# Query and first-chunk phase: completion tracking for block loads that the Vector engine transposes

A Trainium2 kernel in raw Bass, reviewed for correctness before it was run.

## The reference

~~~python
import numpy as np
import jax
import jax.numpy as jnp
def _softmax(x, axis=-1):
    return jax.nn.softmax(x, axis=axis)
def _gelu(x):
    return jax.nn.gelu(x, approximate=True)
def _silu(x):
    return jax.nn.silu(x)
def _sigmoid(x):
    return jax.nn.sigmoid(x)
def _layernorm(x, axis=-1, eps=1e-05):
    m = jnp.mean(x, axis=axis, keepdims=True)
    v = jnp.var(x, axis=axis, keepdims=True)
    return (x - m) / jnp.sqrt(v + eps)
def _scatter_add(tgt, idx, src, axis=0):
    return tgt.at[idx].add(src)
def _segment_sum(src, seg, n):
    return jax.ops.segment_sum(src, seg, n)
kernel_name = 'mk_perceiver_d1_seqx_r2_32679e'
def setup_inputs(seed: int=0):
    np.random.seed(seed)
    _w = jnp.asarray
    def _rec_inputs():
        import jax
        import jax.numpy as jnp
        _rk = jax.random.key(seed)
        x = -0.0002928 + 1 * jax.random.normal(jax.random.fold_in(_rk, 1), (8, 128, 512), jnp.float32)
        _lenS = 128 - jax.random.randint(jax.random.fold_in(_rk, 7), (8,), 0, max(1, 128 // 4) + 1, jnp.int32)
        _lenS2 = 2048 - jax.random.randint(jax.random.fold_in(_rk, 8), (8,), 0, max(1, 2048 // 4) + 1, jnp.int32)
        _ctx_1024P = jax.random.normal(jax.random.fold_in(_rk, 11), (8, 16, 512), jnp.float32)
        _ctx_1024c = jax.random.dirichlet(jax.random.fold_in(_rk, 511), 0.3 * jnp.ones((16,), jnp.float32), (8, 2048))
        _ctx_1024t = jnp.einsum('bsk,bkd->bsd', _ctx_1024c, _ctx_1024P)
        _ctx_1024t = _ctx_1024t * jax.lax.rsqrt(jnp.mean(jnp.square(_ctx_1024t)) + 1e-12) * 0.953939
        ctx_1024 = 4.13588e-05 + 0.999923 * (_ctx_1024t + 0.3 * jax.random.normal(jax.random.fold_in(_rk, 611), (8, 2048, 512), jnp.float32))
        return (x, ctx_1024)
    x, ctx_1024 = _rec_inputs()
    def _L0_xattn_setup():
        import jax, jax.numpy as jnp
        import numpy as np
        FEATURE_DIM = 512
        NUM_HEADS = 16
        HEAD_DIM = FEATURE_DIM // NUM_HEADS
        key = jax.random.key(seed)
        ks = jax.random.split(key, 11)
        B, SQ, SKV, D = (4, 512, 1024, FEATURE_DIM)
        s = 1.0 / np.sqrt(D)
        return {'query': jax.random.normal(ks[0], (B, SQ, D), jnp.float32), 'key': jax.random.normal(ks[1], (B, SKV, D), jnp.float32), 'value': jax.random.normal(ks[2], (B, SKV, D), jnp.float32), 'wq': jax.random.normal(ks[3], (D, D), jnp.float32) * s, 'bq': jnp.zeros((D,), jnp.float32), 'wk': jax.random.normal(ks[4], (D, D), jnp.float32) * s, 'bk': jnp.zeros((D,), jnp.float32), 'wv': jax.random.normal(ks[5], (D, D), jnp.float32) * s, 'bv': jnp.zeros((D,), jnp.float32), 'wo': jax.random.normal(ks[6], (D, D), jnp.float32) * s, 'bo': jnp.zeros((D,), jnp.float32)}
    _L0_xattn_all = _L0_xattn_setup()
    _L0_xattn_in = {k: v for k, v in _L0_xattn_all.items() if k in ('wq', 'bq', 'wk', 'bk', 'wv', 'bv', 'wo', 'bo')}
    del _L0_xattn_all
    def _L0_attn_setup():
        import jax, jax.numpy as jnp
        import numpy as np
        D_MODEL = 512
        NUM_HEADS = 16
        D_HEAD = D_MODEL // NUM_HEADS
        LAMBDA_INIT = 0.8
        EPS = 1e-05
        B, N = (4, 512)
        key = jax.random.key(seed)
        ks = jax.random.split(key, 10)
        w_scale = 1.0 / np.sqrt(D_MODEL)
        d2 = 2 * D_HEAD * NUM_HEADS
        return {'X': jax.random.normal(ks[0], (B, N, D_MODEL), jnp.float32), 'Wq': jax.random.normal(ks[1], (d2, D_MODEL), jnp.float32) * w_scale, 'Wk': jax.random.normal(ks[2], (d2, D_MODEL), jnp.float32) * w_scale, 'Wv': jax.random.normal(ks[3], (d2, D_MODEL), jnp.float32) * w_scale, 'Wo': jax.random.normal(ks[4], (D_MODEL, d2), jnp.float32) * w_scale, 'lq1': jax.random.normal(ks[5], (NUM_HEADS, D_HEAD), jnp.float32), 'lk1': jax.random.normal(ks[6], (NUM_HEADS, D_HEAD), jnp.float32), 'lq2': jax.random.normal(ks[7], (NUM_HEADS, D_HEAD), jnp.float32), 'lk2': jax.random.normal(ks[8], (NUM_HEADS, D_HEAD), jnp.float32), 'rms_scale': jnp.ones((2 * D_HEAD,), jnp.float32)}
    _L0_attn_all = _L0_attn_setup()
    _L0_attn_in = {k: v for k, v in _L0_attn_all.items() if k in ('Wq', 'Wk', 'Wv', 'Wo', 'lq1', 'lk1', 'lq2', 'lk2', 'rms_scale')}
    del _L0_attn_all
    def _L0_ffn_setup():
        import jax, jax.numpy as jnp
        import numpy as np
        THRESHOLD = 0.1
        key = jax.random.key(seed)
        k1, k2, k3 = jax.random.split(key, 3)
        B, S, D, E = (4, 2048, 512, 8)
        inputs = jax.random.normal(k1, (B, S, D), dtype=jnp.float32)
        gate_w = jax.random.normal(k2, (D, E), dtype=jnp.float32) * 0.02
        gate_b = jnp.zeros((E,), dtype=jnp.float32)
        expert_w = jax.random.normal(k3, (E, D, D), dtype=jnp.float32) * 0.02
        expert_b = jnp.zeros((E, D), dtype=jnp.float32)
        return {'inputs': inputs, 'gate_w': gate_w, 'gate_b': gate_b, 'expert_w': expert_w, 'expert_b': expert_b}
    _L0_ffn_all = _L0_ffn_setup()
    _L0_ffn_in = {k: v for k, v in _L0_ffn_all.items() if k in ('gate_w', 'gate_b', 'expert_w', 'expert_b')}
    del _L0_ffn_all
    return {'x': x, 'ctx_1024': ctx_1024, 'L0_xattn_wq': _L0_xattn_in['wq'], 'L0_xattn_bq': _L0_xattn_in['bq'], 'L0_xattn_wk': _L0_xattn_in['wk'], 'L0_xattn_bk': _L0_xattn_in['bk'], 'L0_xattn_wv': _L0_xattn_in['wv'], 'L0_xattn_bv': _L0_xattn_in['bv'], 'L0_xattn_wo': _L0_xattn_in['wo'], 'L0_xattn_bo': _L0_xattn_in['bo'], 'L0_attn_Wq': _L0_attn_in['Wq'], 'L0_attn_Wk': _L0_attn_in['Wk'], 'L0_attn_Wv': _L0_attn_in['Wv'], 'L0_attn_Wo': _L0_attn_in['Wo'], 'L0_attn_lq1': _L0_attn_in['lq1'], 'L0_attn_lk1': _L0_attn_in['lk1'], 'L0_attn_lq2': _L0_attn_in['lq2'], 'L0_attn_lk2': _L0_attn_in['lk2'], 'L0_attn_rms_scale': _L0_attn_in['rms_scale'], 'L0_ffn_gate_w': _L0_ffn_in['gate_w'], 'L0_ffn_gate_b': _L0_ffn_in['gate_b'], 'L0_ffn_expert_w': _L0_ffn_in['expert_w'], 'L0_ffn_expert_b': _L0_ffn_in['expert_b']}
def reference(x, ctx_1024, L0_xattn_wq, L0_xattn_bq, L0_xattn_wk, L0_xattn_bk, L0_xattn_wv, L0_xattn_bv, L0_xattn_wo, L0_xattn_bo, L0_attn_Wq, L0_attn_Wk, L0_attn_Wv, L0_attn_Wo, L0_attn_lq1, L0_attn_lk1, L0_attn_lq2, L0_attn_lk2, L0_attn_rms_scale, L0_ffn_gate_w, L0_ffn_gate_b, L0_ffn_expert_w, L0_ffn_expert_b):
    import jax
    import jax.numpy as jnp
    def _L0_xattn_ref(query, key, value, wq, bq, wk, bk, wv, bv, wo, bo):
        import jax, jax.numpy as jnp
        import numpy as np
        FEATURE_DIM = 512
        NUM_HEADS = 16
        HEAD_DIM = FEATURE_DIM // NUM_HEADS
        B, SQ, D = query.shape
        H, HD = (NUM_HEADS, HEAD_DIM)
        q = (query @ wq.T + bq).reshape(B, SQ, H, HD).transpose(0, 2, 1, 3)
        k = (key @ wk.T + bk).reshape(B, -1, H, HD).transpose(0, 2, 1, 3)
        v = (value @ wv.T + bv).reshape(B, -1, H, HD).transpose(0, 2, 1, 3)
        scores = jnp.einsum('bhqd,bhkd->bhqk', q, k) / jnp.sqrt(jnp.asarray(HD, q.dtype))
        attn = jax.nn.softmax(scores, axis=-1)
        ctx = jnp.einsum('bhqk,bhkd->bhqd', attn, v)
        ctx = ctx.transpose(0, 2, 1, 3).reshape(B, SQ, D)
        return ctx @ wo.T + bo
    def _L0_attn_ref(X, Wq, Wk, Wv, Wo, lq1, lk1, lq2, lk2, rms_scale):
        import jax, jax.numpy as jnp
        import numpy as np
        D_MODEL = 512
        NUM_HEADS = 16
        D_HEAD = D_MODEL // NUM_HEADS
        LAMBDA_INIT = 0.8
        EPS = 1e-05
        B, N = (4, 512)
        b, n, _ = X.shape
        H, dh = (NUM_HEADS, D_HEAD)
        def proj(W):
            return (X @ W.T).reshape(b, n, H, 2 * dh).transpose(0, 2, 1, 3)
        Q, K, V = (proj(Wq), proj(Wk), proj(Wv))
        Q1, Q2 = jnp.split(Q, 2, axis=-1)
        K1, K2 = jnp.split(K, 2, axis=-1)
        lam = jnp.exp(jnp.sum(lq1 * lk1, axis=-1)) - jnp.exp(jnp.sum(lq2 * lk2, axis=-1)) + LAMBDA_INIT
        lam = lam[None, :, None, None]
        scaling = 1.0 / np.sqrt(dh)
        causal = jnp.tril(jnp.ones((n, n), bool))
        A1 = jnp.where(causal, jnp.einsum('bhnd,bhmd->bhnm', Q1, K1) * scaling, -jnp.inf)
        A2 = jnp.where(causal, jnp.einsum('bhnd,bhmd->bhnm', Q2, K2) * scaling, -jnp.inf)
        attn = jax.nn.softmax(A1, axis=-1) - lam * jax.nn.softmax(A2, axis=-1)
        O = jnp.einsum('bhnm,bhmd->bhnd', attn, V)
        rms = jnp.sqrt(jnp.mean(O * O, axis=-1, keepdims=True) + EPS)
        O = O / rms * rms_scale * (1.0 - LAMBDA_INIT)
        Oc = O.transpose(0, 2, 1, 3).reshape(b, n, H * 2 * dh)
        return Oc @ Wo.T
    def _L0_ffn_ref(inputs, gate_w, gate_b, expert_w, expert_b):
        import jax, jax.numpy as jnp
        import numpy as np
        THRESHOLD = 0.1
        d = inputs.shape[-1]
        x = inputs.reshape(-1, d)
        gate_logits = jax.nn.softmax(x @ gate_w + gate_b, axis=-1)
        selected = (gate_logits >= THRESHOLD).astype(x.dtype)
        weights = gate_logits * selected
        wsum = jnp.sum(weights, axis=-1, keepdims=True)
        weights = weights / jnp.where(wsum == 0, jnp.ones_like(wsum), wsum)
        E = expert_w.shape[0]
        out = jnp.zeros((x.shape[0], expert_w.shape[-1]), dtype=x.dtype)
        for e in range(E):
            out = out + weights[:, e:e + 1] * (x @ expert_w[e] + expert_b[e])
        return out.reshape(*inputs.shape[:-1], out.shape[-1])
    x = x + _L0_xattn_ref(_layernorm(x, axis=-1), ctx_1024, ctx_1024, L0_xattn_wq, L0_xattn_bq, L0_xattn_wk, L0_xattn_bk, L0_xattn_wv, L0_xattn_bv, L0_xattn_wo, L0_xattn_bo)
    x = x + _L0_attn_ref(_layernorm(x, axis=-1), L0_attn_Wq, L0_attn_Wk, L0_attn_Wv, L0_attn_Wo, L0_attn_lq1, L0_attn_lk1, L0_attn_lq2, L0_attn_lk2, L0_attn_rms_scale)
    x = x + _L0_ffn_ref(_layernorm(x, axis=-1), L0_ffn_gate_w, L0_ffn_gate_b, L0_ffn_expert_w, L0_ffn_expert_b)
    return x
_drawn_inputs = setup_inputs
def setup_inputs(seed=0):
    import zlib
    import numpy as np
    out = dict(_drawn_inputs(seed))
    spreads = {'L0_xattn_bq': (0.0, 0.356),
     'L0_xattn_bk': (0.0, 0.8),
     'L0_xattn_bv': (0.0, 0.1),
     'L0_xattn_bo': (0.0, 0.1),
     'L0_attn_rms_scale': (1.0, 0.2),
     'L0_ffn_gate_b': (0.0, 0.1),
     'L0_ffn_expert_b': (0.0, 0.1)}
    factors = {}
    for name, (base, spread) in spreads.items():
        noise = np.random.default_rng([zlib.crc32(name.encode()), seed]).standard_normal(out[name].shape)
        drawn = base * np.exp(spread * noise) if base else spread * noise
        out[name] = jnp.asarray(drawn.astype(out[name].dtype))
    for name, factor in factors.items():
        out[name] = (out[name] * factor).astype(out[name].dtype)
    return out
~~~

## The kernel before

This version failed with a semaphore race:

~~~text
SemaphoreRace: DVE (I-660) waits for semaphore $129 a_block_in >= 320, which can be met by SP (I-104) (incremented it to 272), SP (I-105) (incremented it to 288), SP (I-106) (incremented it to 304), SP (I-107) (incremented it to 320) and also by SP (I-133) (incremented it to 720), SP (I-134) (incremented it to 736), SP (I-135) (incremented it to 752), SP (I-136) (incremented it to 768): on hardware the wait may pass after either.
~~~

Parts that the change does not touch are left out, as marked.

~~~python
from contextlib import ExitStack
import numpy as np
import concourse.bass as bass
from concourse import mybir
F32 = mybir.dt.float32
F32R = mybir.dt.float32r
BF16 = mybir.dt.bfloat16
ALU = mybir.AluOpType
ACT = mybir.ActivationFunctionType
AX = mybir.AxisListType
RMAX = bass.bass_isa.ReduceOp.max
P = 128
B = 8
D = 512
KD = D // P
KV = 2048
NB = KV // P
HD = 32
G = D // P
HG = P // HD
TOK = B * P
EPS = 1e-5
SCALE = float(1.0 / np.sqrt(np.float32(HD)))
HEADS = 16
W2 = 2 * HD * HEADS
KB = W2 // P
LAMBDA_INIT = 0.8
NE = 8
THRESHOLD = 0.1
MASKED = 3.0e38
# ... lines 31 to 44 left out
class Shared:
    def __init__(self, nc, ctx):
        def sem(name):
            return ctx.enter_context(nc.semaphore(name))
        self.ident = ctx.enter_context(nc.sbuf_tensor("ident", [P, P], F32))
        self.o_st = ctx.enter_context(nc.sbuf_tensor("b_o", [P, 2, P], F32))
        base = nc.sbuf_base
        ctx.enter_context(nc.sbuf_tensor("arena", [P, 2 * KD * KV], F32))
        side = nc.sbuf_base
        ctx.enter_context(nc.sbuf_tensor("side", [P, KD * KV], F32))
        def at(start, name, *shape, dt=F32, origin=base):
            return nc.alloc_sbuf_tensor_at(name, [P, *shape], dt, offset=origin + 4 * start)[(slice(None),) * (len(shape) + 1)]
        QUARTER = KD * KV // 2
        assert QUARTER == B * D == KD * W2 == 2 * KD * D == KD * TOK
        self.w_sb = [at(2 * QUARTER + (i + 1) * KD * D, f"w_sb{i}", KD, D) for i in range(3)]
        self.cT = [at(i * QUARTER, f"cT{i}", 2, KD, 512, dt=F32R) for i in range(2)]
        self.v = at(2 * QUARTER, "v_sb", NB * D)
        self.x1 = at(0, "x1", B, D)
        self.o_sb = at(QUARTER, "o_sb", G, B, P)
        self.x1T = [at((2 + i) * QUARTER, f"x1T{i}", KD, TOK, dt=F32R) for i in range(2)]
        self.Wo = at(QUARTER, "Wo_sb", KD, W2)
        self.q2 = at(QUARTER, "e_q2", 2, KB // 2, P)
        self.oT = [at(QUARTER + (1 + i) * W2, f"e_oT{i}", KB, P, dt=F32R) for i in range(2)]
        self.zT = at(QUARTER + 3 * W2, "f_zT", TOK)
        self.bias = at(QUARTER, "f_eb", D)
        self.gateT = at(QUARTER + D, "f_gateT", 2, P)
        self.gate = at(QUARTER + D + 2 * P, "f_gate", B, 32)
        self.wkT = [at(i * KD * D, f"wkT{i}", KD, D, dt=F32R, origin=side) for i in range(2)]
        self.wvT = [at((2 + i) * KD * D, f"wvT{i}", KD, D, dt=F32R, origin=side) for i in range(2)]
        self.wo = at(0, "wo_sb", KD, D, origin=side)
        self.woT = [at((2 + i) * KD * D, f"woT{i}", KD, D, dt=F32R, origin=side) for i in range(2)]
        self.v2 = at(0, "v2", B, W2, origin=side)
        self.experts = at(0, "experts_sb", 2, KD, D, origin=side)
        self.q_out = [sem(f"q_out{i}") for i in range(4)]
        self.hi_done = sem("b_hi_done")
        self.split_done = sem("b_split_done")
        self.k_done = sem("b_k_done")
        self.v_done = sem("b_v_done")
        self.o_out = [sem(f"o_out{i}") for i in range(2)]
        self.cin_in = [sem(f"cin_in{i}") for i in range(2)]
        self.raw_in = [sem(f"raw_in{i}") for i in range(2)]
        self.x_in = sem("x_in")
        self.wo_in = sem("wo_in")
        self.wo_full = sem("wo_full")
        self.wo_hi = sem("wo_hi")
        self.wo_lo = sem("wo_lo")
        self.o_in = [sem(f"o_in{i}") for i in range(2)]
        self.wqk_in = [sem(f"wqk_in{i}") for i in range(2)]
        self.Wo_in = sem("Wo_in_s")
        self.expert_in = [sem(f"expert_in{i}") for i in range(2)]
class Norm:
    def __init__(self, nc, ctx, name, parts=((0, B),)):
        self.nc = nc
        self.parts = parts
        self.stats = ctx.enter_context(nc.sbuf_tensor(f"{name}_stats", [P, B, 6], F32))
        self.mv = ctx.enter_context(nc.sbuf_tensor(f"{name}_mv", [P, B, 2], F32))
        self.veps = ctx.enter_context(nc.sbuf_tensor(f"{name}_veps", [P, B], F32))
        self.root = ctx.enter_context(nc.sbuf_tensor(f"{name}_root", [P, B], F32))
        self.rstd = ctx.enter_context(nc.sbuf_tensor(f"{name}_rstd", [P, B], F32))
        self.tmp = ctx.enter_context(nc.sbuf_tensor(f"{name}_tmp", [P, B], F32))
        self.step = ctx.enter_context(nc.semaphore(f"{name}_step"))
        self.root_ready = ctx.enter_context(nc.semaphore(f"{name}_root_ready"))
    def first_step(self, part):
        return sum(2 * (t1 - t0) + 6 for t0, t1 in self.parts[:part])
    def stats_of(self, x, t):
        self.nc.vector.bn_stats(self.stats[:, t, :], x).then_inc(self.step, 1)
    def tile_stats(self, x, t):
        self.stats_of(x[:, t, :], t)
    def vector(self, dve, part=0):
        nc = self.nc
        t0, t1 = self.parts[part]
        cols = slice(t0, t1)
        n = self.first_step(part)
        for t in range(t0, t1):
            n += 1
            dve.wait_ge(self.step, n)
            nc.vector.bn_aggr(self.mv[:, t, :], self.stats[:, t, :]).then_inc(self.step, 1)
        n += t1 - t0
        dve.wait_ge(self.step, n)
        nc.vector.tensor_scalar(self.veps[:, cols], self.mv[:, cols, 1], EPS, None, ALU.add).then_inc(self.step, 1)
        dve.wait_ge(self.root_ready, part + 1)
        nc.vector.reciprocal(self.rstd[:, cols], self.root[:, cols]).then_inc(self.step, 1)
        dve.wait_ge(self.step, n + 2)
        nc.vector.tensor_tensor(self.tmp[:, cols], self.rstd[:, cols], self.rstd[:, cols],
                                ALU.mult).then_inc(self.step, 1)
        dve.wait_ge(self.step, n + 3)
        nc.vector.tensor_tensor(self.tmp[:, cols], self.tmp[:, cols], self.veps[:, cols],
                                ALU.mult).then_inc(self.step, 1)
        dve.wait_ge(self.step, n + 4)
        nc.vector.tensor_scalar(self.tmp[:, cols], self.tmp[:, cols], -0.5, 1.5, ALU.mult,
                                ALU.add).then_inc(self.step, 1)
        dve.wait_ge(self.step, n + 5)
        nc.vector.tensor_tensor(self.rstd[:, cols], self.rstd[:, cols], self.tmp[:, cols],
                                ALU.mult).then_inc(self.step, 1)
    def done(self, dve, part=0):
        dve.wait_ge(self.step, self.first_step(part + 1))
    def scalar(self, act, part=0):
        t0, t1 = self.parts[part]
        act.wait_ge(self.step, self.first_step(part + 1) - 5)
        self.nc.scalar.activation(self.root[:, t0:t1], self.veps[:, t0:t1], ACT.Sqrt).then_inc(self.root_ready, 1)
    def apply(self, x, out, t):
        return self.nc.vector.tensor_scalar(out, x, self.mv[:, t, 0:1], self.rstd[:, t:t + 1],
                                            ALU.subtract, ALU.mult)
def key_place(b, g, c):
    return (g * 4 + c if b % 2 == 0 else c * 4 + g) * 512
def context_place(a, p, n):
    h, kk = divmod(n, 2)
    return a[:, p % 2, 2 * kk:2 * kk + 2, h * 2 * P:(h + 1) * 2 * P]
def load_blocks(sp, rows, out, done):
    blocks = rows.rearrange("(t j) (i c) -> i j t c", j=32, i=4)
    for i in range(4):
        sp.dma_start(out[32 * i:32 * i + 32, :].rearrange("j (t c) -> j t c", c=32), blocks[i]).then_inc(done, 16)
def chunk_columns(ctx_in, p, k):
    return ctx_in[p // 4, (p % 4) * 512:(p % 4 + 1) * 512, k * P:(k + 1) * P]
def two(ps):
    return ps[:, :].rearrange("p (k t) -> p k t", k=2)
def queries_and_first_chunk(nc, x, ctx_in, w, q_d, cin, kT, shared):
    with ExitStack() as ctx:
        def sb(name, shape, dt=F32):
            return ctx.enter_context(nc.sbuf_tensor(name, shape, dt))
        def sem(name):
            return ctx.enter_context(nc.semaphore(name))
        ident, w_sb, wkT, wvT, cT, v = shared.ident, shared.w_sb, shared.wkT, shared.wvT, shared.cT, shared.v
        cin_in = shared.cin_in
        bq = sb("a_bq", [P, KD])
        bk = sb("a_bk", [P, KD])
        wqT = [sb(f"a_wqT{i}", [P, KD, D], F32R) for i in range(2)]
        xT = [sb(f"a_xT{i}", [P, KD, TOK], F32R) for i in range(2)]
        q_st = sb("a_q", [P, 4, 512])
        bank = [ctx.enter_context(nc.psum_tensor(f"a_ps{i}", [P, 512], F32)) for i in range(8)]
        norm = Norm(nc, ctx, "a_norm")
        const = sem("a_const")
        block_in = sem("a_block_in")
        turned = sem("a_turned")
        x_in = [sem(f"a_x_in{i}") for i in range(2)]
        b_in = sem("a_b_in")
        w_in = [sem(f"a_w_in{i}") for i in range(3)]
        full = sem("a_full")
        w_hi = sem("a_w_hi")
        w_lo = sem("a_w_lo")
        x_hi = sem("a_x_hi")
        x_lo = sem("a_x_lo")
        normed = sem("a_normed")
        q_done = sem("a_q_done")
        q_out = shared.q_out
        weights = ((w["wk"], wkT), (w["wv"], wvT), (w["wq"], wqT))
        order = ([("w", 0, k) for k in range(KD)] + [("c", 0, n) for n in range(4)]
                 + [("k", 0, j) for j in range(G)] + [("v", 0, 0), ("v", 0, 1), ("x", 0, 0), ("x", 0, 1), ("v", 0, 2),
                    ("x", 0, 2), ("x", 0, 3), ("v", 0, 3),
                    ("q", 0, 0), ("x", 1, 0), ("x", 1, 1), ("q", 0, 1), ("x", 1, 2), ("x", 1, 3),
                    ("q", 0, 2), ("q", 0, 3)] + [("q", 1, g) for g in range(G)])
        place = {u: i for i, u in enumerate(order)}
        blocks = [("w", 1, k) for k in range(KD)] + [("w", 2, k) for k in range(KD)] + [("c", 1, k) for k in range(KD)]
        ahead = {("k", 0, 2): blocks[0:2], ("k", 0, 3): blocks[2:4], ("v", 0, 2): blocks[4:6], ("v", 0, 3): blocks[6:8],
                 ("q", 0, 1): blocks[8:10], ("q", 0, 2): blocks[10:12]}
        parts = kT[:, :].rearrange("p (g c d) -> p g c d", g=G, c=4)
        xs = [parts[:, t // 2, 1 + t % 2, :] for t in range(B)]
        RING = len(bank)
        block = ctx.enter_context(nc.Block())
        def counted(kind, i, j):
            return order_of[kind].index((kind, i, j)) + 1
        order_of = {kind: [u for u in order if u[0] == kind] for kind in "wcxkvq"}
        for kind, i, j in blocks:
            order_of[kind].append((kind, i, j))
        def turned_place(u):
            return q_st[:, blocks.index(u) % 4, :]
        def split_place(a, u):
            kind, i, j = u
            return weights[i][1][a][:, j, :] if kind == "w" else cT[a][:, 1, j, :]
        def block_place(u):
            kind, i, j = u
            return w_sb[i][:, j, :] if kind == "w" else cin[:, j // 2, j % 2, :]
        @block.sync
        def _(sp):
            def load_context(p, h):
                sp.dma_start(cin[:, h, :, :], ctx_in[0, (2 * p + h) * 2 * P:(2 * p + h + 1) * 2 * P, :]
                             .rearrange("(o p) d -> p o d", p=P)).then_inc(cin_in[h], 16)
            def load_turned(u):
                kind, i, j = u
                rows = weights[i][0][:, j * P:(j + 1) * P] if kind == "w" else chunk_columns(ctx_in, 1, j)
                load_blocks(sp, rows, block_place(u), block_in)
            sp.dma_start(w_sb[0], weights[0][0].rearrange("(o p) d -> p o d", p=P)).then_inc(w_in[0], 16)
            for h in range(2):
                load_context(0, h)
            for g in range(G):
                sp.dma_start(parts[:, g, 1:3, :], x[2 * g:2 * g + 2].rearrange("b p d -> p b d")).then_inc(x_in[g // 2], 16)
            for u in blocks[0:KD]:
                load_turned(u)
            with nc.allow_non_contiguous_dma(reason="512 numbers"):
                sp.dma_start(bk[:, :], w["bk"].rearrange("(g p) -> p g", p=P)).then_inc(b_in, 16)
                sp.dma_start(bq[:, :], w["bq"].rearrange("(g p) -> p g", p=P)).then_inc(b_in, 16)
            for u in blocks[KD:2 * KD]:
                load_turned(u)
            sp.wait_ge(full, place["c", 0, 3] + 1)
            for u in blocks[2 * KD:]:
                load_turned(u)
            for k in range(2):
                sp.wait_ge(turned, 2 * KD + k + 1)
                load_blocks(sp, chunk_columns(ctx_in, 2, k), cin[:, 0, k, :], shared.raw_in[k])
            for n, (_, half, g) in enumerate(order_of["q"]):
                sp.wait_ge(q_done, n + 1)
                sp.dma_start(q_d[g, 4 * half:4 * half + 4].rearrange("b p t -> p b t"),
                             q_st[:, n % 4, :].rearrange("p (b t) -> p b t", b=4)).then_inc(q_out[n % 4], 16)
        @block.gpsimd
        def _(pool):
            make_identity(nc, pool, ident, const)
            for u in blocks:
                kind, done, count = (("w", w_lo, w_hi), ("c", shared.split_done, shared.hi_done))[u[0] == "c"]
                pool.wait_ge(count, counted(*u))
                nc.gpsimd.tensor_tensor(split_place(1, u), turned_place(u), f32(split_place(0, u)),
                                        ALU.subtract).then_inc(done, 1)
        @block.tensor
        def _(pe):
            def wait_evicted(kind, i, j):
                count = counted(kind, i, j)
                if kind == "w":
                    pe.wait_ge(w_lo, count)
                elif kind == "c":
                    pe.wait_ge(shared.split_done, count)
                elif kind == "x":
                    pe.wait_ge(x_lo, count)
                elif kind == "k":
                    pe.wait_ge(shared.k_done, count)
                elif kind == "v":
                    pe.wait_ge(shared.v_done, count)
                else:
                    pe.wait_ge(q_done, count)
            pe.wait_ge(const, 2)
            for u, (kind, i, j) in enumerate(order):
                if u >= RING:
                    wait_evicted(*order[u - RING])
                out = bank[u % RING]
                if kind == "w":
                    if j == 0:
                        pe.wait_ge(w_in[i], 16)
                    for o in range(KD):
                        last = nc.tensor.transpose(out[:, o * P:(o + 1) * P], w_sb[i][:, o, j * P:(j + 1) * P],
                                                   ident[:, :])
                elif kind == "c":
                    h, kk = divmod(j, 2)
                    if kk == 0:
                        pe.wait_ge(cin_in[h], 16 * (i + 1))
                    for k in range(2):
                        for o in range(2):
                            last = nc.tensor.transpose(out[:, (2 * k + o) * P:(2 * k + o + 1) * P],
                                                       cin[:, h, o, (2 * kk + k) * P:(2 * kk + k + 1) * P], ident[:, :])
                elif kind == "x":
                    if j == 0:
                        pe.wait_ge(normed, 4 * i + 4)
                    for t in range(4):
                        last = nc.tensor.transpose(out[:, t * P:(t + 1) * P], xs[4 * i + t][:, j * P:(j + 1) * P],
                                                   ident[:, :])
                elif kind == "k":
                    if j == 0:
                        pe.wait_ge(w_lo, counted("w", 0, KD - 1))
                        pe.wait_ge(shared.split_done, counted("c", 0, 3))
                    for k in range(KD):
                        last = product(nc, out[:, :], [a[:, k, j * P:(j + 1) * P] for a in wkT],
                                       [a[:, 0, k, :] for a in cT], k == 0, k == KD - 1)
                elif kind == "v":
                    if j == 0:
                        pe.wait_ge(w_lo, counted("w", 1, KD - 1))
                    for k in range(KD):
                        last = product(nc, out[:, :], [a[:, 0, k, j * P:(j + 1) * P] for a in cT],
                                       [a[:, k, :] for a in wvT], k == 0, k == KD - 1)
                else:
                    if j == 0:
                        pe.wait_ge(w_lo, counted("w", 2, KD - 1))
                        pe.wait_ge(x_lo, counted("x", i, KD - 1))
                    for k in range(KD):
                        last = product(nc, out[:, :], [a[:, k, j * P:(j + 1) * P] for a in wqT],
                                       [a[:, k, i * 512:(i + 1) * 512] for a in xT], k == 0, k == KD - 1)
                last.then_inc(full, 1)
        @block.scalar
        def _(act):
            for u, (kind, i, j) in enumerate(order):
                if (kind, i, j) == ("k", 0, 0):
                    act.wait_ge(b_in, 32)
                if (kind, i, j) == ("k", 0, 1):
                    norm.scalar(act)
                for t in ahead.get((kind, i, j), ()):
                    act.wait_ge(turned, blocks.index(t) + 1)
                    nc.scalar.activation(split_place(0, t), turned_place(t),
                                         ACT.Copy).then_inc(w_hi if t[0] == "w" else shared.hi_done, 1)
                act.wait_ge(full, u + 1)
                out = bank[u % RING]
                if kind == "w":
                    nc.scalar.activation(weights[i][1][0][:, j, :], out[:, :], ACT.Copy).then_inc(w_hi, 1)
                elif kind == "c":
                    nc.scalar.activation(context_place(cT[0], i, j), two(out), ACT.Copy).then_inc(shared.hi_done, 1)
                elif kind == "x":
                    nc.scalar.activation(xT[0][:, j, i * 512:(i + 1) * 512], out[:, :], ACT.Copy).then_inc(x_hi, 1)
                elif kind == "k":
                    at = key_place(0, j, 0)
                    nc.scalar.activation(kT[:, at:at + 512], out[:, :], ACT.Identity,
                                         bias=bk[:, j:j + 1]).then_inc(shared.k_done, 1)
                elif kind == "v":
                    nc.scalar.activation(v[:, j * D:(j + 1) * D], out[:, :], ACT.Copy).then_inc(shared.v_done, 1)
                else:
                    n = order_of["q"].index((kind, i, j))
                    if n >= 4:
                        act.wait_ge(q_out[n % 4], 16)
                    nc.scalar.activation(q_st[:, n % 4, :], out[:, :], ACT.Identity,
                                         bias=bq[:, j:j + 1]).then_inc(q_done, 1)
        @block.vector
        def _(dve):
            def turn(u):
                n = blocks.index(u)
                dve.wait_ge(block_in, 16 * 4 * (n + 1))
                if n >= 4:
                    kind, i, j = blocks[n - 4]
                    dve.wait_ge(w_lo if kind == "w" else shared.split_done, counted(kind, i, j))
                nc.vector.transpose(turned_place(u), block_place(u)).then_inc(turned, 1)
            def statistics(half):
                dve.wait_ge(x_in[half], 32)
                for t in range(4 * half, 4 * half + 4):
                    norm.stats_of(xs[t], t)
            def applied(half):
                for t in range(4 * half, 4 * half + 4):
                    norm.apply(xs[t], xs[t], t).then_inc(normed, 1)
            for u, (kind, i, j) in enumerate(order):
                if (kind, i, j) == ("k", 0, 0):
                    statistics(0)
                    statistics(1)
                    norm.vector(dve)
                    norm.done(dve)
                    for t in blocks[0:KD]:
                        turn(t)
                    applied(0)
                elif (kind, i, j) == ("v", 0, 1):
                    applied(1)
                    for t in blocks[KD:2 * KD]:
                        turn(t)
                elif (kind, i, j) == ("q", 0, 0):
                    for t in blocks[2 * KD:]:
                        turn(t)
                count = counted(kind, i, j)
                out = bank[u % RING]
                if kind == "w":
                    hi, lo = [a[:, j, :] for a in weights[i][1]]
                    dve.wait_ge(w_hi, count)
                    nc.vector.tensor_tensor(lo, out[:, :], f32(hi), ALU.subtract).then_inc(w_lo, 1)
                elif kind == "c":
                    hi, lo = [context_place(a, i, j) for a in cT]
                    dve.wait_ge(shared.hi_done, count)
                    nc.vector.tensor_tensor(lo, two(out), f32(hi), ALU.subtract).then_inc(shared.split_done, 1)
                elif kind == "x":
                    hi, lo = [a[:, j, i * 512:(i + 1) * 512] for a in xT]
                    dve.wait_ge(x_hi, count)
                    nc.vector.tensor_tensor(lo, out[:, :], f32(hi), ALU.subtract).then_inc(x_lo, 1)
def cross_attention(nc, x, ctx_in, w, q_d, o_d, cin, kT, shared):
    with ExitStack() as ctx:
        def sb(name, shape, dt=F32):
            return ctx.enter_context(nc.sbuf_tensor(name, shape, dt))
        def sem(name):
            return ctx.enter_context(nc.semaphore(name))
        SLOTS = B * G
        SLOT = 8
        CHUNK = 4
        BUFS = 7
        FIRST, LAST = SLOT, (SLOTS + 4) * SLOT + 3
        ADDS = 2 * CHUNK - 1
        MAXIMA = CHUNK * CHUNK
        TAIL = SLOTS - 4
        def steps(beat, first, every, count):
            n, r = divmod(beat - first, every)
            return n if r == 0 and 0 <= n < count else None
        def transposed(beat):
            n = steps(beat, -SLOT, 2, SLOTS * CHUNK)
            return None if n is None or n < 2 * CHUNK else divmod(n, CHUNK)
        def turned_next(beat):
            return transposed(beat + 2)
        def projected(beat):
            return divmod(beat, SLOT) if 0 <= beat < SLOTS * SLOT else None
        def score_step(beat):
            return steps(beat, 20, 2, SLOTS * CHUNK)
        def move_step(beat):
            return score_step(beat - 1)
        def turned_slot(beat):
            return steps(beat, 27, SLOT, SLOTS)
        def spread_slot(beat):
            return steps(beat, 28, SLOT, SLOTS)
        def exp_step(beat):
            return steps(beat, 30, 2, SLOTS * CHUNK)
        def value_steps(beat):
            n = steps(beat, 34, 4, SLOTS * CHUNK // 2)
            return () if n is None else (2 * n, 2 * n + 1)
        def sum_slot(beat):
            return steps(beat, 40, SLOT, SLOTS)
        def normal_slot(beat):
            return steps(beat, 40, SLOT, SLOTS)
        BANKS = 3
        RING, BANK, LAST_IN = {}, {}, {}
        def enter(unit, beat):
            banks = BANKS if beat < SLOTS * SLOT else BANKS - 1
            RING[unit] = len(RING)
            BANK[unit] = RING[unit] % banks
            LAST_IN[unit] = after[BANK[unit]]
            after[BANK[unit]] = unit
        after = [None] * BANKS
        for beat in range(FIRST, LAST):
            if (x0 := projected(beat)) is not None:
                p0, u0 = x0
                enter(("KV"[u0 // CHUNK], p0, u0 % CHUNK), beat)
            if (s0 := turned_slot(beat)) is not None:
                enter(("M", s0, 0), beat)
            if (s0 := spread_slot(beat)) is not None:
                enter(("B", s0, 0), beat)
        def value_places(b, t):
            c, i = divmod(t, CHUNK)
            first, step = ((t * D, P), (i * CHUNK * D + c * P, D), (c * D + i * P, CHUNK * D))[b % 3]
            return [first + g * step for g in range(G)]
        ident, cT, v = shared.ident, shared.cT, shared.v
        wkT, wvT = shared.wkT, shared.wvT
        ones = sb("b_ones", [P, HD])
        bk = sb("b_bk", [P, G])
        bv = sb("b_bv", [P, G])
        q = sb("b_q", [P, 3, P])
        s = sb("b_s", [P, BUFS, CHUNK, HG * P])
        mx = sb("b_mx", [P, HG, P])
        top = sb("b_top", [P, 2, HG])
        spread = sb("b_spread", [P, HG, P])
        mb = sb("b_mb", [P, HG * P])
        acc = sb("b_acc", [P, 2, HG * P])
        rD = sb("b_rD", [P, P])
        oq = sb("b_oq", [P, P])
        o_st = shared.o_st
        work = [ctx.enter_context(nc.psum_tensor(f"b_work{i}", [P, 512], F32)) for i in range(BANKS)]
        psS = ctx.enter_context(nc.psum_tensor("b_psS", [P, HG, 512], F32))
        psO = ctx.enter_context(nc.psum_tensor("b_psO", [P, 512], F32))
        const = sem("b_const")
        turned = sem("b_turned")
        bias_in = sem("b_bias_in")
        q_in = [sem(f"b_q_in{i}") for i in range(3)]
        work_full = sem("b_work_full")
        hi_done, split_done, k_done, v_done = shared.hi_done, shared.split_done, shared.k_done, shared.v_done
        mx_done = sem("b_mx_done")
        s_moved = sem("b_s_moved")
        top_done = sem("b_top_done")
        spread_done = sem("b_spread_done")
# ... lines 485 to 497 left out
        def _(sp):
# ... lines 499 to 506 left out
            def load_chunk(p, k):
                load_blocks(sp, chunk_columns(ctx_in, p, k), cin[:, 0, k % 2, :], shared.raw_in[k % 2])
            for n in range(3):
                load_queries(n)
# ... lines 511 to 685 left out
        def _(act):
            act.wait_ge(bias_in, 32)
            for beat in range(FIRST, LAST):
                if beat > FIRST and (x0 := projected(beat - 1)) is not None:
# ... lines 690 to 699 left out
                    else:
# ... lines 701 to 710 left out
                        else:
                            rows = v.rearrange("p (g r) -> p g r", r=step)
                            if step == D:
                                first = at[0] // D
                                out = rows[:, first:first + G, at[0] % D:at[0] % D + P]
                            else:
                                out = rows[:, :, at[0]:at[0] + P]
                            nc.scalar.activation(out, bank[:, :].rearrange("p (g r) -> p g r", g=G),
                                                 ACT.Copy).then_inc(v_done, 1)
# ... lines 720 to 757 left out
        def _(dve):
# ... lines 759 to 765 left out
            for beat in range(FIRST, LAST):
# ... lines 767 to 798 left out
                if (n := score_step(beat)) is not None:
                    dve.wait_ge(s_full, n + 1)
                    for t in range(CHUNK):
# ... lines 802 to 804 left out
                        else:
                            dve.wait_ge(mx_done, n * CHUNK + t)
                            nc.vector.tensor_tensor(mx[:, :, :], part, mx[:, :, :], ALU.max).then_inc(mx_done, 1)
def transpose_units(nc, pe, bank, ident, src, blocks, u, full, lo_done):
    for k in range(src.shape[2] // P):
        for o4 in range(blocks // 4):
            if u >= len(bank):
                pe.wait_ge(lo_done, u - len(bank) + 1)
# ... lines 813 to 818 left out
class SelfConstants:
    def __init__(self, nc, ctx):
        def sb(name, shape, dt=F32):
            return ctx.enter_context(nc.sbuf_tensor(name, shape, dt))
# ... lines 823 to 828 left out
        self.qk_in = [ctx.enter_context(nc.semaphore(f"e_qk_in{i}")) for i in range(2)]
def output_projection(nc, w, w_next, o_d, wn, consts, shared):
    with ExitStack() as ctx:
        def sb(name, shape, dt=F32):
            return ctx.enter_context(nc.sbuf_tensor(name, shape, dt))
        def sem(name):
            return ctx.enter_context(nc.semaphore(name))
# ... lines 836 to 847 left out
        psL = ctx.enter_context(nc.psum_tensor("c_psL", [P, 512], F32))
# ... lines 849 to 853 left out
        bank = [ctx.enter_context(nc.psum_tensor(f"c_ps{i}", [P, 512], F32)) for i in range(4)]
# ... lines 855 to 863 left out
        U_X = B
# ... lines 865 to 985 left out
class SelfBuffers:
    def __init__(self, nc, ctx, wn_at, shared):
        base = nc.sbuf_base
        ctx.enter_context(nc.sbuf_tensor("wT", [P, 4 * KD * W2], F32))
        def at(start, name, *shape, dt=F32, origin=base):
            return nc.alloc_sbuf_tensor_at(name, [P, *shape], dt, offset=origin + 4 * start)[(slice(None),) * (len(shape) + 1)]
        SIZE = KD * W2
# ... lines 993 to 1006 left out
def self_projections(nc, w, q2_d, k2_d, v2, wn, bufs, consts, shared):
    with ExitStack() as ctx:
        def sb(name, shape, dt=F32):
            return ctx.enter_context(nc.sbuf_tensor(name, shape, dt))
        def sem(name):
            return ctx.enter_context(nc.semaphore(name))
# ... lines 1013 to 1015 left out
        bank = [ctx.enter_context(nc.psum_tensor(f"d_ps{i}", [P, 512], F32)) for i in range(8)]
# ... lines 1017 to 1021 left out
        TU = KD * KB // 4
        PU = KB * 2
        U_QT, U_KT, U_Q, U_VT, U_K, U_OT = 0, TU, 2 * TU, 2 * TU + PU, 3 * TU + PU, 3 * TU + 2 * PU
        U_V = U_OT + KB
# ... lines 1026 to 1118 left out
def differential_attention_and_experts(nc, w_next, out_d, q2_d, k2_d, v2, bufs, consts, shared, norm):
    with ExitStack() as ctx:
        def sb(name, shape, dt=F32):
            return ctx.enter_context(nc.sbuf_tensor(name, shape, dt))
        def sem(name):
            return ctx.enter_context(nc.semaphore(name))
        N = KB // 2
# ... lines 1126 to 1141 left out
        psS = ctx.enter_context(nc.psum_tensor("e_psS", [P, HG, N, P], F32))
        psA = ctx.enter_context(nc.psum_tensor("e_psA", [P, N, P], F32))
        psO = [ctx.enter_context(nc.psum_tensor(f"e_psO{i}", [P, 512], F32)) for i in range(2)]
        psW = ctx.enter_context(nc.psum_tensor("e_psW", [P, 512], F32))
# ... lines 1146 to 1196 left out
        Z_STEPS = 12
# ... lines 1198 to 1300 left out
        def _(pe):
# ... lines 1302 to 1305 left out
            def scores(b, hf):
                pe.wait_ge(qk_in[hf], b * 32 + 32)
                for u in range(N):
                    for j in range(HG):
                        rows = slice(j * HD, (j + 1) * HD)
                        last = nc.tensor.matmul(psS[:, j, u, :], q2[rows, hf, u, :], k2[rows, hf, u, :],
                                                start=False, stop=u == N - 1)
                last.then_inc(s_full, 1)
# ... lines 1314 to 1378 left out
            def experts():
                pe.wait_ge(expert_lo[0], 1)
                for n, (kind, e, t) in enumerate(units):
# ... lines 1382 to 1409 left out
                    else:
                        if t == 0:
                            pe.wait_ge(gateT_done, 1)
                            pe.wait_ge(bias_in, 16 * HG)
                            pe.wait_ge(unit_done, before_unit(n + 3))
                        rows = slice(t * 32, (t + 1) * 32)
                        nc.tensor.matmul(bank, gateT[rows, e, :], bias[rows, :], start=True,
                                         stop=True).then_inc(unit_full, 1)
            def batch(b, front, back, out, end):
# ... lines 1419 to 1655 left out
def perceiver_layer(nc, x, ctx_in, wx, wa, wf, out):
    q_d = nc.dram_tensor("q_scratch", [G, B, P, P], F32).ap()
    o_d = nc.dram_tensor("o_scratch", [G, B, P, P], F32).ap()
    q2_d = nc.dram_tensor("q2_scratch", [B, 2, P, KB // 2, P], F32).ap()
    k2_d = nc.dram_tensor("k2_scratch", [B, 2, P, KB // 2, P], F32).ap()
    with ExitStack() as ctx:
        shared = Shared(nc, ctx)
        with ExitStack() as inner:
            cin = inner.enter_context(nc.sbuf_tensor("cin", [P, 2, 2, D], F32))
            kT = inner.enter_context(nc.sbuf_tensor("b_kT", [P, G * KV], F32))
# ... lines 1666 to 1669 left out
        with ExitStack() as late:
            consts = SelfConstants(nc, late)
            wn_at = nc.sbuf_base
            wn = late.enter_context(nc.sbuf_tensor("wn", [P, 2, KB, D], F32))
# ... lines 1674 to 1677 left out
_XATTN = ("wq", "bq", "wk", "bk", "wv", "bv", "wo", "bo")
_ATTN = ("Wq", "Wk", "Wv", "Wo", "lq1", "lk1", "lq2", "lk2", "rms_scale")
_FFN = ("gate_w", "gate_b", "expert_w", "expert_b")
_INS = (["x", "ctx_1024"] + [f"L0_xattn_{n}" for n in _XATTN] + [f"L0_attn_{n}" for n in _ATTN]
        + [f"L0_ffn_{n}" for n in _FFN])
def kernel(**inputs):
# ... lines 1684 to 1687 left out
    for name in _INS:
        a = np.ascontiguousarray(inputs[name])
        arrays[f"in_{name}"] = a
        aps[name] = nc.dram_tensor(f"in_{name}", a.shape, mybir.dt.from_np(a.dtype), kind="ExternalInput").ap()
    out = nc.dram_tensor("out_0", [B, P, D], F32, kind="ExternalOutput").ap()
# ... lines 1693 to 1697 left out
~~~

## The change

The first phase loads the `wv` and `wq` weights and the second context chunk as 32x32 blocks. DVE transposes each block into a staging slot, ACT and Pool then split it into high and low parts. All twelve block loads used to count on one semaphore, so a wait for one block could be met by a later block's DMAs. The change gives each block its own semaphore, and DVE waits for exactly the 64 that this block's four DMAs add.

~~~diff
--- before.py
+++ after.py
@@ -173,9 +173,9 @@
         q_st = sb("a_q", [P, 4, 512])
         bank = [ctx.enter_context(nc.psum_tensor(f"a_ps{i}", [P, 512], F32)) for i in range(8)]
         norm = Norm(nc, ctx, "a_norm")
         const = sem("a_const")
-        block_in = sem("a_block_in")
+        block_in = [sem(f"a_block_in{n}") for n in range(3 * KD)]
         turned = sem("a_turned")
         x_in = [sem(f"a_x_in{i}") for i in range(2)]
         b_in = sem("a_b_in")
         w_in = [sem(f"a_w_in{i}") for i in range(3)]
@@ -221,9 +221,9 @@
                              .rearrange("(o p) d -> p o d", p=P)).then_inc(cin_in[h], 16)
             def load_turned(u):
                 kind, i, j = u
                 rows = weights[i][0][:, j * P:(j + 1) * P] if kind == "w" else chunk_columns(ctx_in, 1, j)
-                load_blocks(sp, rows, block_place(u), block_in)
+                load_blocks(sp, rows, block_place(u), block_in[blocks.index(u)])
             sp.dma_start(w_sb[0], weights[0][0].rearrange("(o p) d -> p o d", p=P)).then_inc(w_in[0], 16)
             for h in range(2):
                 load_context(0, h)
             for g in range(G):
@@ -349,9 +349,9 @@
         @block.vector
         def _(dve):
             def turn(u):
                 n = blocks.index(u)
-                dve.wait_ge(block_in, 16 * 4 * (n + 1))
+                dve.wait_ge(block_in[n], 16 * 4)
                 if n >= 4:
                     kind, i, j = blocks[n - 4]
                     dve.wait_ge(w_lo if kind == "w" else shared.split_done, counted(kind, i, j))
                 nc.vector.transpose(turned_place(u), block_place(u)).then_inc(turned, 1)
~~~

## The check

The check is the build for the chip, then a run in the instruction-level simulator with its race detector on. The run must end, and the outputs must be finite and agree with the reference within bounds. The ways it can end:

A. it passes
B. a data race: two accesses to the same memory (SBUF, PSUM or DRAM) that nothing orders, a PSUM bank conflict among them
C. a semaphore race: a wait that different increments can meet, or an increment or clear that is not ordered with a wait and can change what the wait sees
D. deadlock or hang: instructions wait on each other for ever, whether the build finds the cycle, the simulator stops, or the run times out
E. NaN or inf turns up in an output or on the way
F. wrong values: finite, but they differ from the reference by more than the check allows
G. a read of memory that was never written or still holds another tile's data, or an access out of bounds
H. the build refuses the kernel: no space, an operand or instruction that the hardware rules do not allow, or a check of the builder such as low-precision accumulation
I. the chip stops the program with an error

## The review, before the run

**Block semaphores.** `load_blocks` issues four DMAs of +16 on `block_in[blocks.index(u)]`, and `turn` waits `block_in[n], 16 * 4`. Each semaphore is used by one block once, so 64 is the whole total and no other increment can meet the wait. This follows the Trainium skill's DMA page, which asks for one semaphore per in-flight slot. Eleven more semaphores bring this phase to about 55 with the shared ones. The reported race is closed.

**Other semaphores in this phase.**
- `x_in[half]` gets 2 x 16 against a wait of 32, and `b_in` gets 2 x 16 against 32. Both are totals.
- `w_lo` gets 4 from DVE, then 8 from Pool. Pool's first needs `w_hi` >= 5, which needs `turned` >= 1, which DVE issues after its own four. Ordered.
- `split_done` has the same shape: 4 from DVE, then 4 from Pool.
- `q_out[n % 4]`: the second DMA on a slot follows ACT's wait for the first. Safe.

**Loads and reuse.**
- Blocks 8..11 overwrite `cin` only after `full` >= 8, when PE has finished all four context transposes.
- The chunk 2 loads wait for `turned` >= 9 and >= 10, which are the readers of `cin[:, 0, 0]` and `cin[:, 0, 1]`.
- `v` columns 0..2047 stop where `w_sb[0]` begins. `xs` uses columns c = 1, 2 of `kT`, and the keys use c = 0.

**PSUM.** Bank reuse at `u >= RING` waits for the last reader. DVE reads a bank only after ACT's `w_hi`, `hi_done` or `x_hi` increment.

**Progress.** PE `v,0,0` needs `w_lo` >= 8, which comes from turns 0..3 and ACT's work ahead of `k,0,2` and `k,0,3`. PE `q,0,0` needs `w_lo` >= 12, which comes from turns 4..7. No cycle found.

**Layout.** Block (i, t) holds rows t*32+j and columns 32i+c. A 32x32 transpose in place of each block gives the full transpose.

**Staging slots, the place that deserves the least trust.** `turned_place` returns `q_st[:, blocks.index(u) % 4, :]`. The query results go to `q_st[:, n % 4, :]` in the same tensor.

Turns 4..7 are safe. Each waits for Pool's `w_lo` of the block four earlier, and no query has been written yet.

Turns 8..11 run on DVE at `("q", 0, 0)` and write slots 0..3. The queries `q,0,0` to `q,0,3` also write slots 0..3, from ACT.

Slot 0 in detail:
- DVE's turn(8) waits only for `block_in[8]` >= 64 and `w_lo` >= 9.
- ACT's `q,0,0` write waits for `full` >= 21. PE reaches that after `w_lo` >= 12 and `x_lo` >= 4, and DVE's part of both comes before turn(8).
- So nothing puts the DVE write before or after the ACT write.
- The outgoing DMA of `q_st[:, 0]` waits for `q_done` >= 1, and turn(8) does not wait for `q_out[0]`. That pair is unordered too.

No execution order is correct here. ACT reads turned block 8 from slot 0 only ahead of `("q", 0, 1)`, after its own `q,0,0` write to that slot. If DVE goes first, the context block is lost. If DVE goes second, the query tile can be lost before its DMA reads it.

Slots 1..3 have a second conflict. ACT reads block 9 and then writes `q,0,1` into slot 1. Pool's low-part subtraction still reads `turned_place` there after `hi_done`, and ACT never waits for `split_done`.

The earlier failure was at turn(4), before turn(8) in DVE order, so that run need not have reported this conflict. With the semaphore race gone, the next report should be the overlap in `a_q`. Wrong values would follow, but the race detector should speak first.

Chances: A 4%, B 85%, C 5%, D 1%, E 0.5%, F 3%, G 1%, H 0.5%, I 0%.

Forecast: B.

## The result

The version failed with a data race.

~~~text
RaceCondition: Single-core race (core 0)
WRITE(a_q) without proper synchronization with prior op WRITE(a_q) which is DVE instruction #51, but this WRITE is only synchronized with DVE instructions through #50.
Prior Instruction I-681 : DVE StreamTranspose wait:S[a_w_lo]>=9 out=[dt.float32@a_q_set:[[2048, 128], [1, 512]]] in=[dt.float32@cin_set:[[2048, 128], [1, 512]]]  update:S[a_turned]++1
Current Instruction I-551 : ACT Activation wait:S[a_full]>=21 out=[dt.float32@a_q_set:[[2048, 128], [1, 512]]] in=[dt.float32@a_ps4_set:[[512, 128], [1, 512]], dt.float32@a_bq_set:[[4, 128], [1, 1]], 1, 0] func=ActivationFunctionType.Identity  update:S[a_q_done]++1
~~~

## The repair

A later version passed the same check. Against the failing version:

~~~diff
--- before.py
+++ after.py
@@ -201,19 +201,19 @@
         xs = [parts[:, t // 2, 1 + t % 2, :] for t in range(B)]
         RING = len(bank)
         block = ctx.enter_context(nc.Block())
         def counted(kind, i, j):
             return order_of[kind].index((kind, i, j)) + 1
         order_of = {kind: [u for u in order if u[0] == kind] for kind in "wcxkvq"}
         for kind, i, j in blocks:
             order_of[kind].append((kind, i, j))
         def turned_place(u):
-            return q_st[:, blocks.index(u) % 4, :]
+            return w_sb[0][:, blocks.index(u) % 4, :]
         def split_place(a, u):
             kind, i, j = u
             return weights[i][1][a][:, j, :] if kind == "w" else cT[a][:, 1, j, :]
         def block_place(u):
             kind, i, j = u
             return w_sb[i][:, j, :] if kind == "w" else cin[:, j // 2, j % 2, :]
         @block.sync
         def _(sp):
             def load_context(p, h):
~~~

## Why

**The fault.** Two functions share one four-slot tensor. `turned_place` returns `q_st[:, blocks.index(u) % 4, :]`, which DVE's transposes write and ACT and Pool read. ACT also writes each finished query tile to `q_st[:, n % 4, :]`.

**Naming the two instructions.** I-681 waits for `a_w_lo` >= 9. In `turn`, n = 8 looks up `blocks[4]`, which is `("w", 2, 0)`. That unit's count is 4 + 4 + 1 = 9, so I-681 is turn(8), the transpose of `("c", 1, 0)` into slot 8 % 4 = 0.

I-551 waits for `a_full` >= 21, so u = 20. Position 20 of `order` follows 4 w, 4 c, 4 k and the eight mixed v and x units, and it is `("q", 0, 0)`. Its bank is 20 % 8 = 4, the `a_ps4` of the message. Its n is 0, so it also writes slot 0.

**Why ACT is ordered only through DVE #50.** The DVE work before turn(8) is:
- 8 low-part subtractions for w and c, then 8 `bn_stats`, 8 `bn_aggr` and 6 further norm steps: 30;
- turns 0..3 and `applied(0)`: 38;
- `applied(1)` and turns 4..7: 46;
- the four x subtractions: 50.

Number 51 is turn(8). PE's `("q", 0, 0)` waits for `x_lo` at `counted("x", i, KD - 1)` = 4, which is DVE #50, and ACT waits for PE through `full`. Nothing ties ACT's write to #51 in either direction. The tool reports the first half of this: ACT's write is synchronised with DVE only through #50.

**Both orders lose data.** ACT reads block 8 from slot 0 only ahead of `("q", 0, 1)`, after its own `q,0,0` write. If ACT writes last, it splits a query tile in place of the context block. If DVE writes last, the query tile is destroyed. SP cannot have saved it, because SP waits for `turned` >= 9 and >= 10 before its query loop, so the store of `q,0,0` always follows turn(8).

**A second conflict (not run).** Slots 1..3 have turn and ACT read in order, with ACT's query write later in ACT's program. Pool's subtraction still reads `turned_place` there after `hi_done`, and ACT does not wait for `split_done`. The run stopped at the first report and does not show this one.

**Relation to the change.** The sharing was already in the earlier version. That run stopped at a wait for 320 = 16 * 4 * 5, which is turn(4). The per-block semaphores removed that report and neither cause nor cure this one.

**The repair.** Its one changed line is `return w_sb[0][:, blocks.index(u) % 4, :]`. DVE's output and the ACT and Pool inputs all go through this function, so the whole staging buffer moves. `q_st` is left with ACT as its only writer and SP's stores as its reader, guarded by `q_out` from n = 4. This cures both the reported pair and the Pool conflict; it does not merely silence the check.

`w_sb[0]` is free by then. Only PE's units `("w", 0, 0..3)` read the weights loaded there. DVE's own w subtractions before turn(0) wait for `w_hi` up to 4, and ACT posts those after `full` up to 4. Blocks 0..7 land in `w_sb[1]` and `w_sb[2]`. In this phase `v` fills columns 0..2047 of its region, and `w_sb[0]` starts at 2048. The slot shape is the same 512 columns of F32, and the waits for reuse four blocks later are unchanged.

**Not settled.** The next phase writes `v` over the bytes of `w_sb[0]`, and many of the lines that order those writes after Pool's last reads are left out. The passing run is the evidence that they are ordered. No run shows what wrong values the failing version would have produced.

## On a chip

It would do harm on a chip: either the high and low parts of a context block would be made from a query tile, or a context block would be stored as queries, with no error raised by anything shown. This rests on the code, where both orders lose data, and on the Trainium skill's architecture page, which says the engines run in parallel and that unsynchronised access to the same memory is a real hazard; no chip run is shown.

## The review in hindsight

The forecast and the pair of instructions were right. The deciding step was "Slot 0 in detail". It listed what turn(8) waits for and what ACT's `q,0,0` write waits for, and saw that PE's `x_lo` >= 4 covers only DVE work before turn(8). The run names exactly those two writes. The remark that the earlier run had stopped at turn(4) also holds, since 320 is 16 * 4 * 5.

There is one real flaw. The review says of turn(8) and the outgoing DMA: "That pair is unordered too." They are ordered. SP runs `sp.wait_ge(turned, 2 * KD + k + 1)`, first with the value 9, before its query loop, so the store always follows turn(8).

For the same reason "the query tile can be lost before its DMA reads it" is too weak. When DVE writes second, the tile is always lost. That SP line is what supports "No execution order is correct here", and the review stated that sentence without it.

## What to carry to other kernels

When a change removes the first report of a checker, trace the work just past that point: the earlier run stopped there and says nothing about what follows. Where two index functions map onto the same slots of one tensor, list every writer and reader per slot across both uses, and find the wait that orders each pair. Follow waits on the DMA-issuing engine too, since its program order may fix an order that the compute engines' own waits do not show.
